# A change to a kernel

A Trainium2 kernel in Tile for eight cores. Each change is traced through the code before it is run; then its result is given, and at the end why.

## The inputs

From the reference program:

~~~python
kernel_name = 'mk_decoder_preln_d1_seqx_r4_683c66'
~~~

The reference program's inputs, by name, type and shape, before any split over the cores:

~~~text
x: bfloat16 [32, 128, 256]
ctx_1024: bfloat16 [32, 128, 256]
L0_attn_Wq: bfloat16 [256, 256]
L0_attn_bq: bfloat16 [256]
L0_attn_Wk: bfloat16 [256, 256]
L0_attn_bk: bfloat16 [256]
L0_attn_Wv: bfloat16 [256, 256]
L0_attn_bv: bfloat16 [256]
L0_attn_Wo: bfloat16 [256, 256]
L0_attn_bo: bfloat16 [256]
L0_xattn_Wq: bfloat16 [256, 256]
L0_xattn_Wk: bfloat16 [256, 256]
L0_xattn_Wv: bfloat16 [256, 256]
L0_ffn_w1_w: bfloat16 [1024, 256]
L0_ffn_w1_s: bfloat16 [1024]
L0_ffn_w2_w: bfloat16 [1024, 256]
L0_ffn_w2_s: bfloat16 [1024]
L0_ffn_h1_w: bfloat16 [1024, 1024]
L0_ffn_h1_s: bfloat16 [1024]
L0_ffn_h2_w: bfloat16 [1024, 1024]
L0_ffn_h2_s: bfloat16 [1024]
L0_ffn_w3_w: bfloat16 [256, 1024]
L0_ffn_w3_s: bfloat16 [256]
~~~

## The kernel

This version passes the check below. Parts that the changes do not touch are left out, as marked.

~~~python
from contextlib import ExitStack
from concourse import mybir
F32 = mybir.dt.float32
BF16 = mybir.dt.bfloat16
ACT = mybir.ActivationFunctionType
ALU = mybir.AluOpType
AX = mybir.AxisListType
ENG = mybir.EngineType
GROUPS = [list(range(8))]
EIGHT = ("core_a", "core_b", "hbm")
NB = 4
def input_shard_spec():
    rows = (EIGHT, None)
    vec = (EIGHT,)
    return {
# ... lines 16 to 19 left out
        "L0_ffn_h1_w": rows,
        "L0_ffn_h2_w": rows,
        "L0_ffn_w3_w": rows,
        "L0_ffn_w1_s": vec,
        "L0_ffn_w2_s": vec,
        "L0_ffn_h1_s": vec,
# ... lines 26 to 45 stand in the diff
        self.rels, self.slot, self.t = 0, None, None
# ... lines 47 to 138 stand in the diff
                    cost += 108
                rows = o.rows
# ... lines 141 to 172 stand in the diff
        for d in o.deps:
            if d.eng != o.eng:
                t = max(t, d.end + (0 if d.eng == "X" else 350 if d.eng == "WIRE" or o.eng == "WIRE" else 190))
            elif o.eng not in ("PE", "WIRE"):
                t = max(t, d.end + 125)
        return t
def kernel(tc, ins, outs):
# ... lines 180 to 183 left out
    def idle(slot, n):
        t = pp.tile([128, 512], F32, name="idle", tag=f"p{slot}", bufs=1)
        for _ in range(n):
            pe.matmul(t[:, 0:128], lhsT=zeros["w"][:], rhs=zeros["w"][:], start=True, stop=True)
    plan = Plan(idle)
    op = plan.op
    with ExitStack() as stack:
# ... lines 191 to 198 left out
        class Buf:
            def __init__(self, shape, dtype, name, bufs):
                self.args = (shape, dtype, name, bufs)
                self.t = None
            def __getitem__(self, k):
                if self.t is None:
                    shape, dtype, name, bufs = self.args
# ... lines 206 to 213 left out
        bias = single([128, 3, 256], BF16, "bias")
# ... lines 215 to 223 left out
        x_bf = single([128, NB, 256], BF16, "x_bf")
        ctx_bf = single([128, NB, 256], BF16, "ctx_bf")
        wnat, nat, came = {}, {}, {}
# ... lines 227 to 243 left out
        bo = single([128, 256], BF16, "bo")
# ... lines 245 to 251 left out
        bv = single([128, 256], BF16, "bv")
# ... lines 253 to 268 left out
        v1 = [single([128, 16, 17], BF16, f"v1_{b}") for b in range(NB)]
        v2 = [single([128, 16, 17], BF16, f"v2_{b}") for b in range(NB)]
        negm = [single([128, 4, 32], BF16, f"negm{i}") for i in range(2 * NB)]
        def mk_band():
# ... lines 273 to 275 left out
        def mk_par():
            dve.tensor_reduce(out=par[:], in_=band[:].rearrange("p j a d -> p a j d"), axis=AX.XY, op=ALU.add)
            dve.tensor_scalar(out=parq[:], in0=par[:], scalar1=0.25, scalar2=None, op0=ALU.mult)
        def mk_causal():
# ... lines 280 to 282 left out
        def mk_ones():
            for t in v1 + v2:
                pool.memset(t[:, :, 16:17], 1.0)
        def mk_sel(j):
            def f():
                if j == 0:
                    pool.memset(esel[:], 0.0)
                pool.affine_select(out=esel[:], in_=esel[:], compare_op=ALU.not_equal, fill=1.0,
                                   base=-32 * j, pattern=[[-1, 4], [0, 128]], channel_multiplier=1)
            return f
        def mk_negm():
# ... lines 294 to 325 stand in the diff
        h1a = single([128, 8, 8, 128], BF16, "h1_all")
        h2m = single([128, 8, 128], BF16, "h2_mine")
        h2a = single([128, 8, 8, 128], BF16, "h2_all")
        w3m = single([128, 8, 32], BF16, "w3_mine")
        w3a = single([128, 8, 8, 32], BF16, "w3_all")
        y = single([128, NB, 256], BF16, "y")
# ... lines 332 to 339 left out
        link, landed = {}, []
        def open_link():
            link["cc"] = stack.enter_context(
                tc.collective(replica_groups=GROUPS, shared_outs=[d for d, _ in shared], sems=len(shared)))
        def send(i):
            cc = link["cc"]
# ... lines 346 to 353 stand in the diff
                if extra is None:
# ... lines 355 to 366 stand in the diff
                        for kb in range(2):
                            c = (w * 2 + kb) * 128
# ... lines 369 to 392 stand in the diff
            rs = Buf([128, 1], F32, "rs", 4)
            xn = Buf([128, 256], BF16, "xn", 4)
            def stats():
                dve.bn_stats(out=st[:], in_=src)
            def aggr():
                dve.bn_aggr(out=mv[:], in_=st[:])
            def eps():
                dve.tensor_scalar(out=ve[:], in0=mv[:, 1:2], scalar1=1e-5, scalar2=None, op0=ALU.add)
            def rstd():
                pool.tensor_tensor(out=rs[:], in0=ve[:], in1=halfneg[:], op=ALU.pow)
# ... lines 403 to 421 stand in the diff
                          start=(kb == 0), stop=(kb == 1 and bi is None))
            if bi is not None:
                pe.matmul(ps[:, 0:256], lhsT=ones[:], rhs=bias[:, bi, :], start=False, stop=True)
        def chan_major(ps, col, xT, w, bi=None):
            for mb in range(2):
                dst = ps[:, col + mb * 128 : col + mb * 128 + 128]
                for kb in range(2):
                    pe.matmul(dst, lhsT=w(kb, mb), rhs=xT[:, kb, :],
                              start=(kb == 0), stop=(kb == 1 and bi is None))
                if bi is not None:
                    pe.matmul(dst, lhsT=bias[:, bi, mb * 128 : mb * 128 + 128], rhs=ones[:], start=False, stop=True)
        def plain(n):
# ... lines 434 to 441 stand in the diff
                chan_major(bk, 0, cT, plain("xattn_Wk"))
            def even():
                (dve.tensor_scalar_mul if ("kT", b) in ON_DVE else act.mul)(flat(kT[:, b, 0]), bk[:, 0:256], 0.25)
            def odd():
                if ("kT1", b) in ON_DVE:
                    dve.tensor_scalar(out=flat(kT[:, b, 1]), in0=bk[:, 0:256], scalar1=parq[:, 1:2], scalar2=None, op0=ALU.mult)
                else:
                    act.mul(out=flat(kT[:, b, 1]), in_=bk[:, 0:256], mul=parq[:, 1:2])
# ... lines 450 to 463 stand in the diff
                    if first:
                        psum(o)
                    for blk in range(2):
                        for pr in range(2):
                            h, c = blk * 8 + j * 2 + pr, (blk * 2 + pr) * 128
                            pe.matmul(o[:, h * 17 : h * 17 + 17], lhsT=pts[j][:, c : c + 128],
                                      rhs=v[:, h, :], start=True, stop=True)
# ... lines 471 to 484 stand in the diff
            qm = Buf([128, 2, 128], BF16, "qm", 3)
            def mqk():
                psum(q)
                chan_major(q, 0, xT, plain("attn_Wq"), 0)
                chan_major(q, 256, xT, plain("attn_Wk"), 1)
            def mv():
                psum(sv)
                tok_major(sv, xT, "attn_Wv", 2 if V_BIAS[b] == "e" else None)
            def vadd(eng, src):
                return lambda: eng.tensor_tensor(out=v1[b][:, :, 0:16], in0=heads(src()), in1=heads(bv[:]), op=ALU.add)
            def phi():
                dve.scalar_tensor_tensor(out=flat(qk[:]), in0=e[:], scalar=1.0, in1=q[:], op0=ALU.min, op1=ALU.max)
            def odd():
                if b in ODD_ACT:
# ... lines 499 to 520 stand in the diff
                    for p in range(2):
                        for j in range(4):
                            if blk == 0 and p == 0:
                                psum(sb[j])
                            g = slice(32 * j, 32 * j + (32 if p else 16))
                            c = (blk * 2 + p) * 128
# ... lines 527 to 537 stand in the diff
                return lambda: act.copy(out=flat(pts[j][:]), in_=sb[j][:])
            def on_sbuf(j):
                return lambda: dve.tensor_tensor(out=flat(pts[j][:]), in0=flat(pts[j][:]), in1=flat(causal[:]), op=ALU.mult)
            def on_pool(j):
                return lambda: pool.affine_select(out=pts[j][:], in_=pts[j][:], compare_op=ALU.is_ge, fill=0.0,
                                                  base=0, pattern=[[0, 4], [1, 128]], channel_multiplier=-1)
            done = {}
            for how in "pds":
                for j in range(4):
# ... lines 547 to 559 stand in the diff
                def __init__(self, p):
# ... lines 561 to 568 stand in the diff
            def floor():
                dve.tensor_scalar(out=den[:], in0=hv(o)[:, :, 16:17], scalar1=1e-6, scalar2=None, op0=ALU.add)
            def inv():
                dve.reciprocal(out=rec[:], in_=den[:])
# ... lines 573 to 605 stand in the diff
                    for p in range(2):
                        for j in range(4):
                            if blk == 0 and p == 0:
                                psum(sb[j])
                            g = slice(32 * j, 32 * j + (32 if p else 16))
# ... lines 611 to 623 stand in the diff
                    return lambda: dve.tensor_reduce(out=nm[:, j, 0:4], in_=sb[j][:].rearrange("p (s k) -> p s k", s=4),
                                                     axis=AX.X, op=ALU.max, negate=True)
                tb = Bank("mm", BF16)
                nmT = Buf([128, 128], BF16, "nmT", 3)
                def mt():
                    psum(tb)
                    pe.transpose(tb[:, 0:128], flat(nm[:]), ident[:])
                def scores():
# ... lines 632 to 638 left out
                def shift():
                    for s in range(4):
                        for j in js:
                            g = slice(32 * j, 32 * j + 32)
                            pe.matmul(ab[j][:, s * 128 : s * 128 + 128], lhsT=esel[g, s, :], rhs=nmT[g, :],
# ... lines 644 to 660 stand in the diff
                dve.reciprocal(out=rec[:], in_=hv(o)[:, :, 16:17])
            def norm():
                dve.tensor_tensor(out=heads(ao[:]), in0=hv(o)[:, :, 0:16],
                                  in1=rec[:].broadcast_to([128, 16, 16]), op=ALU.mult)
# ... lines 665 to 675 stand in the diff
            hB = single([128, 8, 128], BF16, f"hB{b}")
# ... lines 677 to 683 stand in the diff
                    psum(ps)
                    for i in range(2):
                        for w in range(2):
                            c = (w * 2 + i) * 128
                            for kb in range(2):
                                pe.matmul(ps[:, c : c + 128], lhsT=fa[:, m0 + i, w, kb, :], rhs=x3T[:, b, kb, :],
                                          start=(kb == 0), stop=(kb == 1))
                def half():
                    dve.scalar_tensor_tensor(out=flat(t[:]), in0=flat(g[:]), scalar=1.0, in1=ps[:, 0:256],
                                             op0=ALU.add, op1=ALU.mult)
                def gate():
                    dve.tensor_tensor(out=flat(hA[:, m0 : m0 + 2, :]), in0=ps[:, 256:512], in1=flat(t[:]), op=ALU.mult)
                def up():
# ... lines 697 to 711 stand in the diff
                    def mm(k0, ps=ps, m0=m0):
                        def fn():
                            if k0 == 0:
                                psum(ps)
                            for i in range(4):
                                for kb in (k0, k0 + 1):
                                    pe.matmul(ps[:, i * 128 : i * 128 + 128], lhsT=wa[:, m0 + i, kb, :], rhs=src[:, kb, :],
                                              start=(kb == 0 and i == 0), stop=(kb == 7 and i == 3))
                        return fn
                    def gelu(ps=ps, m0=m0):
# ... lines 722 to 734 stand in the diff
                    def fn():
                        if k0 == 0:
                            psum(ps)
                        for kb in range(k0, k1):
                            pe.matmul(ps[:, 0 : c1 - c0], lhsT=hC[:, kb, :], rhs=w3a[:, c0 // 32 : c1 // 32, kb, :],
                                      start=(kb == 0), stop=(kb == 7))
                    return fn
                def add(ps=ps, c0=c0, c1=c1):
                    dve.tensor_tensor(out=y[:, b, c0:c1], in0=ps[:, 0 : c1 - c0], in1=x2[:, b, c0:c1], op=ALU.add)
                def give(i=i, c0=c0, c1=c1):
                    send(4 + b + i)
# ... lines 746 to 756 stand in the diff
        prep("attn_Wo", "Wo")
        prep("xattn_Wk", "xWk")
        prep("xattn_Wv", "xWv")
        prep("xattn_Wq", "xWq")
# ... lines 761 to 763 left out
        for b in range(NB):
            kr, vr = ctx_side(b)
            x3.append(attn2(b, attn1(b), kr, vr))
# ... lines 767 to 771 stand in the diff
~~~

## The check

Each version is built for the chip and then run in the instruction-level simulator with its race detector on. The run must end, and the outputs must be finite and agree with the reference within bounds. A version can fail by a data race, a semaphore race, a deadlock, NaN or inf, wrong values, a read of memory that it has not written, or a refusal by the build. The simulator fills memory that was never written with NaN and refuses most reads of bytes that still belong to an earlier tile. Tile gives a tile its slot at its first write; tiles of one tag take their slots in the order in which the code first writes them, while other ready work may be reordered; a deadlock over slots is found when the kernel is built.

## Change 1, to the kernel above

~~~diff
--- before.py
+++ after.py
@@ -26,20 +26,42 @@
         "L0_ffn_h2_s": vec,
         "L0_ffn_w3_s": vec,
     }
-STAGGER = 12000
-SWITCH, ROWS = 3000, 0
-ORDER = {}
-for _n in ("ln1", "qk", "v1", "s1", "mask1", "pv1", "o1", "ln2", "q2", "l2", "max2", "st2", "exp2", "pv2", "ln3",
-           "ctxk", "ctxv", "silu", "h1", "h2", "w3", "fw"):
-    ORDER.update({(_n, _b): 0 for _b in range(NB)})
-ORDER.update({_n: 0 for _n in ("Wq", "Wk", "Wv", "Wo", "xWk", "xWv", "xWq")})
-ON_DVE = {"Wq"}
-MASKS = ["ddps"] * NB
-X2_POOL = set()
-GATE_POOL = set()
-V_BIAS = ["e"] * NB
-ODD_ACT = set()
+ON_DVE = {
+    ("aT", 2), ("cT", 1), ("kT1", 0), ("kT1", 3), ("nmT", 0), ("nmT", 2), ("nmT", 3), ("q2", 2), ("q2", 3),
+    ("x3T", 1), ("x3T", 2), ("xT1", 1), ("xT2", 0), ("xT2", 3), "Wo", "Wv", "xWv",
+}
+MASKS = ["dspp", "dppp", "dppp", "dppp"]
+X2_POOL = {1}
+GATE_POOL = {(0, 0), (0, 2), (1, 0), (1, 2), (2, 0), (2, 2), (3, 0), (3, 2)}
+V_BIAS = ["e", "p", "e", "e"]
+ODD_ACT = {2}
 HALVES = set()
+SEQUENCE = [
+    9, 0, 2, 1, 3, 52, 53, 12, 54, 130, 55, 10, 131, 13, 132, 14, 56, 133, 11, 209, 57, 134, 58, 210, 135, 211, 59,
+    212, 136, 287, 45, 288, 137, 213, 60, 15, 8, 289, 46, 63, 61, 7, 138, 141, 162, 62, 214, 142, 139, 64, 65, 240,
+    215, 66, 18, 24, 67, 71, 16, 143, 216, 72, 25, 68, 17, 69, 140, 74, 26, 30, 217, 70, 75, 144, 73, 145, 27, 218,
+    83, 76, 77, 150, 220, 78, 28, 146, 79, 31, 151, 29, 80, 148, 40, 147, 81, 221, 152, 82, 149, 20, 19, 84, 21, 5,
+    219, 153, 85, 154, 155, 32, 156, 6, 222, 86, 223, 47, 157, 290, 87, 22, 158, 226, 88, 123, 159, 89, 23, 124,
+    160, 291, 33, 125, 90, 161, 318, 292, 34, 224, 49, 91, 48, 227, 92, 228, 230, 93, 225, 163, 94, 229, 164, 293,
+    95, 127, 35, 96, 202, 4, 126, 50, 100, 203, 294, 51, 99, 231, 232, 204, 295, 97, 233, 234, 36, 206, 98, 205, 37,
+    165, 101, 103, 235, 102, 236, 166, 104, 167, 237, 298, 38, 168, 105, 296, 280, 39, 238, 107, 239, 109, 169, 281,
+    241, 106, 297, 282, 242, 108, 110, 284, 111, 170, 283, 243, 112, 299, 300, 113, 301, 171, 244, 128, 114, 302,
+    172, 245, 115, 41, 304, 303, 116, 207, 306, 246, 117, 129, 118, 308, 173, 119, 285, 42, 247, 307, 286, 174, 120,
+    175, 208, 309, 310, 43, 248, 179, 305, 121, 44, 122, 177, 249, 311, 363, 178, 358, 366, 176, 364, 368, 359, 365,
+    361, 312, 182, 369, 360, 180, 370, 181, 372, 362, 313, 371, 183, 367, 314, 373, 381, 184, 374, 250, 187, 375,
+    382, 251, 185, 383, 315, 186, 384, 252, 385, 253, 188, 316, 254, 189, 190, 376, 256, 377, 255, 378, 317, 379,
+    257, 319, 380, 258, 191, 260, 259, 320, 261, 192, 391, 193, 264, 321, 392, 194, 322, 393, 323, 324, 195, 394,
+    262, 196, 386, 325, 263, 197, 326, 198, 266, 387, 265, 327, 328, 395, 199, 388, 329, 267, 268, 200, 269, 389,
+    201, 270, 401, 271, 390, 272, 406, 402, 404, 415, 403, 407, 409, 411, 405, 408, 416, 273, 396, 412, 410, 274,
+    397, 275, 413, 276, 330, 414, 331, 419, 335, 420, 398, 421, 333, 399, 424, 417, 400, 425, 418, 277, 426, 332,
+    427, 334, 278, 422, 428, 279, 336, 454, 423, 337, 444, 455, 449, 456, 445, 447, 458, 446, 450, 452, 338, 448,
+    451, 459, 339, 429, 460, 453, 342, 461, 430, 457, 431, 432, 343, 467, 341, 468, 340, 469, 433, 344, 345, 346,
+    347, 470, 348, 349, 434, 350, 435, 471, 351, 436, 352, 353, 437, 354, 462, 438, 355, 463, 464, 465, 356, 439,
+    466, 440, 357, 501, 441, 487, 442, 502, 497, 443, 503, 488, 490, 492, 489, 498, 477, 491, 499, 493, 495, 472,
+    494, 504, 473, 496, 500, 510, 511, 474, 505, 506, 507, 508, 478, 509, 479, 520, 521, 515, 516, 480, 475, 481,
+    512, 476, 513, 482, 514, 483, 522, 484, 517, 485, 518, 486, 523, 519, 524, 530, 525, 526, 531, 527, 532, 528,
+    533, 529, 534,
+]
 class Bank:
     def __init__(self, kind, dtype=F32):
         self.kind, self.dtype = kind, dtype
@@ -47,92 +69,46 @@
     def __getitem__(self, k):
         return self.t[k]
 class Op:
-    def __init__(self, eng, cost, fn, deps, prio, acq, rel, table, rows):
-        self.eng, self.cost, self.fn, self.deps, self.prio = eng, cost, fn, deps, prio
+    def __init__(self, eng, cost, fn, deps, acq, rel, table, rows):
+        self.eng, self.cost, self.fn, self.deps = eng, cost, fn, deps
         self.acq, self.rel, self.table, self.rows = acq, rel, table, rows
-        self.end, self.due = None, 0
+        self.end = None
 class Plan:
     KINDS = {"mm": (0, 1, 2, 3), "f": (2, 3, 0, 1), "s": (4, 5, 6, 7)}
     def __init__(self, idle):
         self.ops = []
         self.idle = idle
-    def op(self, eng, cost, fn, deps=(), prio=0, acq=(), rel=(), table=None, rows=False):
-        o = Op(eng, cost, fn, [d for d in deps if d is not None], (prio, len(self.ops)), list(acq), list(rel), table, rows)
+    def op(self, eng, cost, fn, deps=(), acq=(), rel=(), table=None, rows=False):
+        o = Op(eng, cost, fn, [d for d in deps if d is not None], list(acq), list(rel), table, rows)
         for b in o.rel:
             b.rels += 1
         self.ops.append(o)
         return o
     def at(self, t):
-        o = Op("X", 0, None, [], (0, 0), [], [], None, False)
+        o = Op("X", 0, None, [], [], [], None, False)
         o.end = t
         return o
-    def order(self):
+    def order(self, sequence):
         free = {e: 0.0 for e in ("PE", "ACT", "DVE", "POOL", "WIRE")}
         slot_free = [0.0] * 8
         table, rows = "exp", False
         s_left = sum(1 for o in self.ops if any(b.kind == "s" for b in o.acq))
-        f_begun = False
         out = []
-        users = {}
-        for o in reversed(self.ops):
-            o.way = o.cost + 190 + max(getattr(o, "way", 0), o.due)
-            for d in o.deps:
-                d.way = max(getattr(d, "way", 0), o.way)
-        for o in self.ops:
-            o.prio = (o.prio[0] - o.way, o.prio[1])
-            o.missing = 0
-            for d in o.deps:
-                if d.eng != "X":
-                    o.missing += 1
-                    users.setdefault(id(d), []).append(o)
-        ready = [o for o in self.ops if o.missing == 0]
-        for o in ready:
-            o.after = self.after(o)
-        def slots_for(banks):
-            pick, t = [], 0.0
-            for b in banks:
-                allowed = list(self.KINDS[b.kind])
-                if b.kind == "f" and s_left == 0:
-                    allowed += self.KINDS["s"]
-                allowed = [i for i in allowed if i not in pick]
-                if not allowed:
-                    return None, None
-                i = min(allowed, key=lambda i: slot_free[i])
-                if slot_free[i] == float("inf"):
-                    return None, None
-                pick.append(i)
-                t = max(t, slot_free[i])
-            return pick, t
-        while ready:
-            best = {}
-            for o in ready:
-                t = max(free[o.eng], o.after)
-                pick = []
-                if o.acq:
-                    pick, tb = slots_for(o.acq)
-                    if pick is None:
-                        continue
-                    t = max(t, tb + 190)
-                best.setdefault(o.eng, []).append((t, o, pick))
-            choice = None
-            for e, cand in best.items():
-                t0 = min(c[0] for c in cand)
-                now = [c for c in cand if c[0] <= t0 + 60]
-                c = min(now, key=lambda c: self.rank(c[1], table, rows))
-                soon = [h for h in cand if h[1].prio < c[1].prio and t0 + 60 < h[0] < c[0] + c[1].cost - 60 and h[0] < t0 + 350]
-                if soon:
-                    h = min(soon, key=lambda h: self.rank(h[1], table, rows))
-                    c = min((x for x in now if x[0] + x[1].cost <= h[0] + 60), key=lambda x: self.rank(x[1], table, rows), default=h)
-                if choice is None or c[0] < choice[0]:
-                    choice = c
-            t, o, pick = choice
+        for i in sequence:
+            o = self.ops[i]
+            t, pick = max(free[o.eng], self.after(o)), []
+            for b in o.acq:
+                allowed = self.KINDS[b.kind] + (self.KINDS["s"] if b.kind == "f" and s_left == 0 else ())
+                pick.append(min((i for i in allowed if i not in pick), key=lambda i: slot_free[i]))
+                t = max(t, slot_free[pick[-1]] + 190)
+            assert t < float("inf"), "no bank"
             cost = o.cost
             if o.eng == "PE":
                 begun = max(free["PE"], 700)
                 n = int((t - begun - 50) / 107 if t < 5000 else (t - begun - 100) * 0.85 / 66)
                 unused = [i for i in range(8) if i not in pick and slot_free[i] <= begun]
                 if n > 0 and unused:
-                    out.append(Op("PE", 0, lambda n=n, i=unused[0]: self.idle(i, n), [], 0, [], [], None, False))
+                    out.append(lambda n=n, i=unused[0]: self.idle(i, n))
                 if t < 5000:
                     cost *= 1.62
                 if o.rows and not rows:
@@ -141,32 +117,19 @@
             if o.table and o.table != table:
                 cost += 1283
                 table = o.table
-            o.start = t
             o.end = t + cost
             free[o.eng] = o.end
             for b, i in zip(o.acq, pick):
                 b.slot, b.done = i, 0.0
                 slot_free[i] = float("inf")
-                f_begun = f_begun or b.kind == "f"
-            if any(b.kind == "s" for b in o.acq):
-                s_left -= 1
+            s_left -= any(b.kind == "s" for b in o.acq)
             for b in o.rel:
                 b.rels -= 1
                 b.done = max(b.done, o.end)
                 if b.rels == 0:
                     slot_free[b.slot] = b.done
-            ready.remove(o)
-            for u in users.get(id(o), ()):
-                u.missing -= 1
-                if u.missing == 0:
-                    u.after = self.after(u)
-                    ready.append(u)
-            out.append(o)
+            out.append(o.fn)
         return out
-    @staticmethod
-    def rank(o, table, rows):
-        late = SWITCH if o.table and o.table != table else ROWS if o.rows and not rows else 0
-        return o.prio[0] + late, o.prio[1]
     @staticmethod
     def after(o):
         t = 0.0
@@ -294,32 +257,31 @@
             for b in range(NB):
                 for t in negm[2 * b : 2 * b + (2 if b in HALVES else 1)]:
                     pool.memset(t[:], 0.0)
-        c_band = op("POOL", 1057, mk_band, prio=0)
-        c_par = op("DVE", 399, mk_par, [c_band], prio=0)
-        c_causal = op("POOL", 1165, mk_causal, prio=0)
-        c_ones = op("POOL", 568, mk_ones, [c_causal], prio=0)
-        c_sel = [op("POOL", 579 if j else 1165, mk_sel(j), [plan.at(7000)], prio=0) for j in range(4)]
-        c_negm = op("POOL", 540 + 135 * len(HALVES), mk_negm, [plan.at(7000)], prio=0)
+        c_band = op("POOL", 1057, mk_band)
+        c_par = op("DVE", 399, mk_par, [c_band])
+        c_causal = op("POOL", 1165, mk_causal)
+        c_ones = op("POOL", 568, mk_ones, [c_causal])
+        c_sel = [op("POOL", 579 if j else 1165, mk_sel(j), [plan.at(7000)]) for j in range(4)]
+        c_negm = op("POOL", 540 + 135 * len(HALVES), mk_negm, [plan.at(7000)])
         wT, wready = {}, {}
-        def evac(key, prio, n, dst, src, deps, rel, half=False):
+        def evac(key, n, dst, src, deps, rel, half=False):
             if key in ON_DVE:
                 cost = (n / 1.92 if half else n / 0.96) + 66
-                return op("DVE", cost, lambda: dve.tensor_copy(out=dst(), in_=src()), deps, prio, rel=rel)
-            return op("ACT", n / 1.2 + 51, lambda: act.copy(out=dst(), in_=src()), deps, prio, rel=rel)
+                return op("DVE", cost, lambda: dve.tensor_copy(out=dst(), in_=src()), deps, rel=rel)
+            return op("ACT", n / 1.2 + 51, lambda: act.copy(out=dst(), in_=src()), deps, rel=rel)
         def flat(t):
             return t.rearrange("p a b -> p (a b)")
         def prep(n, key):
             wT[n] = single([128, 2, 256], BF16, n + "T")
             b = Bank("mm", BF16)
-            prio = ORDER[key]
             def mm():
                 psum(b)
                 for kb in range(2):
                     for mb in range(2):
                         c = kb * 256 + mb * 128
                         pe.transpose(b[:, c : c + 128], wnat[n][:, mb, kb * 128 : kb * 128 + 128], ident[:])
-            t = op("PE", 264, mm, [came[n]], prio, acq=[b])
-            wready[n] = evac(key, prio, 512, lambda: flat(wT[n][:]), lambda: b[:, 0:512], [t], [b], True)
+            t = op("PE", 264, mm, [came[n]], acq=[b])
+            wready[n] = evac(key, 512, lambda: flat(wT[n][:]), lambda: b[:, 0:512], [t], [b], True)
         fm = single([128, 2, 2, 128], BF16, "w12_mine")
         fa = single([128, 8, 2, 2, 128], BF16, "w12_all")
         h1m = single([128, 8, 128], BF16, "h1_mine")
@@ -346,8 +308,8 @@
             d, s = shared[i]
             inc = cc.remote_dma_broadcast_einops(d, s, remote_sem=cc.sems[i], repeat="R p f -> S p R f")
             cc.wait_inc(cc.sems[i], inc, acquire=[d])
-        c_link = op("POOL", 200, open_link, prio=0)
-        def scaled(n, prio, extra=None):
+        c_link = op("POOL", 200, open_link)
+        def scaled(n, extra=None):
             t, s = nat[n]
             o = single(list(t.shape), BF16, n + "sc")
             def f():
@@ -355,12 +317,11 @@
                     dve.tensor_scalar(out=o[:], in0=t[:], scalar1=s[:], scalar2=None, op0=ALU.mult)
                 else:
                     dve.tensor_scalar(out=o[:], in0=t[:], scalar1=s[:], scalar2=extra, op0=ALU.mult, op1=ALU.mult)
-            return o, op("DVE", 129 + t.shape[1] * 0.261, f, [came[n]], prio)
+            return o, op("DVE", 129 + t.shape[1] * 0.261, f, [came[n]])
         def ffn_weight(i):
             b = Bank("mm", BF16)
-            prio = ORDER["fw", i]
             if i == 0:
-                srcs = [scaled("w1", prio, 0.5), scaled("w2", prio)]
+                srcs = [scaled("w1", 0.5), scaled("w2")]
                 def mm():
                     psum(b)
                     for w, (o, _) in enumerate(srcs):
@@ -369,24 +330,24 @@
                             pe.transpose(b[:, c : c + 128], o[:, kb * 128 : kb * 128 + 128], ident[:])
                 cols, dst = 512, shared[0][1]
             else:
-                srcs = [scaled(("h1", "h2", "w3")[i - 1], prio)]
+                srcs = [scaled(("h1", "h2", "w3")[i - 1])]
                 p = 32 if i == 3 else 128
                 cols, dst = 8 * p, shared[i][1]
                 def mm():
                     psum(b)
                     for kb in range(8):
                         pe.transpose(b[:, kb * p : kb * p + p], srcs[0][0][:, kb * 128 : kb * 128 + 128], ident[0:p, 0:p])
-            t = op("PE", 260 if i == 0 else 500, mm, [o for _, o in srcs], prio, acq=[b])
-            e = evac(("fw", i), prio, cols, lambda: dst, lambda: b[:, 0:cols], [t], [b], True)
-            g = op("POOL", 100, lambda: send(i), [e, c_link], prio)
-            landed.append(op("WIRE", cols * 5.69, lambda: None, [g], prio))
+            t = op("PE", 260 if i == 0 else 500, mm, [o for _, o in srcs], acq=[b])
+            e = evac(("fw", i), cols, lambda: dst, lambda: b[:, 0:cols], [t], [b], True)
+            g = op("POOL", 100, lambda: send(i), [e, c_link])
+            landed.append(op("WIRE", cols * 5.69, lambda: None, [g]))
         x1 = single([128, NB, 256], F32, "x1")
         x2 = single([128, NB, 256], F32, "x2")
         kT = single([128, NB, 2, 2, 128], BF16, "kT")
         x3T = single([128, NB, 2, 128], BF16, "x3T")
         def heads(t):
             return t.rearrange("p (h d) -> p h d", h=16)
-        def layernorm(src, deps, prio, cost=323):
+        def layernorm(src, deps, cost=323):
             st = Buf([128, 6], F32, "st", 4)
             mv = Buf([128, 2], F32, "mv", 4)
             ve = Buf([128, 1], F32, "ve", 4)
@@ -403,19 +364,19 @@
             def norm():
                 dve.tensor_scalar(out=xn[:], in0=src, scalar1=mv[:, 0:1], scalar2=rs[:],
                                   op0=ALU.subtract, op1=ALU.mult)
-            a = op("DVE", 335, stats, deps, prio)
-            a = op("DVE", 75, aggr, [a], prio)
-            a = op("DVE", 70, eps, [a], prio)
-            r = op("POOL", 505, rstd, [a], prio - 60)
-            return xn, op("DVE", cost, norm, [r], prio)
-        def flip(src, ready, dst, prio, key):
+            a = op("DVE", 335, stats, deps)
+            a = op("DVE", 75, aggr, [a])
+            a = op("DVE", 70, eps, [a])
+            r = op("POOL", 505, rstd, [a])
+            return xn, op("DVE", cost, norm, [r])
+        def flip(src, ready, dst, key):
             b = Bank("mm", BF16)
             def mm():
                 psum(b)
                 for kb in range(2):
                     pe.transpose(b[:, kb * 128 : kb * 128 + 128], src[:, kb * 128 : kb * 128 + 128], ident[:])
-            t = op("PE", 130, mm, ready, prio, acq=[b])
-            return evac(key, prio, 256, dst, lambda: b[:, 0:256], [t], [b], True)
+            t = op("PE", 130, mm, ready, acq=[b])
+            return evac(key, 256, dst, lambda: b[:, 0:256], [t], [b], True)
         def tok_major(ps, xT, w, bi=None):
             for kb in range(2):
                 pe.matmul(ps[:, 0:256], lhsT=xT[:, kb, :], rhs=wT[w][:, kb, :],
@@ -434,8 +395,7 @@
             return lambda kb, mb: wT[n][:, kb, mb * 128 : mb * 128 + 128]
         def ctx_side(b):
             cT = Buf([128, 2, 128], BF16, "cT", 3)
-            pk, pw = ORDER["ctxk", b], ORDER["ctxv", b]
-            f = flip(ctx_bf[:, b, :], [came["ctx"]], lambda: flat(cT[:]), min(pk, pw), ("cT", b))
+            f = flip(ctx_bf[:, b, :], [came["ctx"]], lambda: flat(cT[:]), ("cT", b))
             bk, bv = Bank("mm"), Bank("mm")
             def mk():
                 psum(bk)
@@ -450,14 +410,15 @@
             def mv():
                 psum(bv)
                 tok_major(bv, cT, "xattn_Wv")
-            t = op("PE", 264, mk, [f, wready["xattn_Wk"]], pk, acq=[bk])
-            k = [op("DVE", 335, even, [t], pk, rel=[bk]) if ("kT", b) in ON_DVE else op("ACT", 264, even, [t], pk, rel=[bk]),
-                 op("DVE", 394, odd, [t, c_par], pk, rel=[bk]) if ("kT1", b) in ON_DVE
-                 else op("ACT", 357, odd, [t, c_par], pk, rel=[bk])]
-            t = op("PE", 264, mv, [f, wready["xattn_Wv"]], pw, acq=[bv])
-            v = evac(("v2", b), pw, 256, lambda: v2[b][:, :, 0:16], lambda: heads(bv[:, 0:256]), [t, c_ones], [bv])
+            t = op("PE", 264, mk, [f, wready["xattn_Wk"]], acq=[bk])
+            k = [op("DVE", 335, even, [t], rel=[bk]) if ("kT", b) in ON_DVE
+                 else op("ACT", 264, even, [t], rel=[bk]),
+                 op("DVE", 394, odd, [t, c_par], rel=[bk]) if ("kT1", b) in ON_DVE
+                 else op("ACT", 357, odd, [t, c_par], rel=[bk])]
+            t = op("PE", 264, mv, [f, wready["xattn_Wv"]], acq=[bv])
+            v = evac(("v2", b), 256, lambda: v2[b][:, :, 0:16], lambda: heads(bv[:, 0:256]), [t, c_ones], [bv])
             return k, v
-        def pv(pts, ready, extra, v, prio):
+        def pv(pts, ready, extra, v):
             o = Bank("mm")
             def mm(j, first):
                 def fn():
@@ -471,14 +432,14 @@
                 return fn
             ts = []
             for i, j in enumerate(ready):
-                ts.append(op("PE", 86, mm(j, i == 0), [ready[j], extra] + ts[-1:], prio, acq=[o] if i == 0 else ()))
+                ts.append(op("PE", 86, mm(j, i == 0), [ready[j], extra] + ts[-1:], acq=[o] if i == 0 else ()))
             return o, ts[-1]
         def hv(o):
             return o[:, 0:272].rearrange("p (h e) -> p h e", e=17)
         def attn1(b):
-            xn, r = layernorm(x_bf[:, b, :], [came["x"]], ORDER["ln1", b], 256)
+            xn, r = layernorm(x_bf[:, b, :], [came["x"]], 256)
             xT = Buf([128, 2, 128], BF16, "xT", 4)
-            f = flip(xn, [r], lambda: flat(xT[:]), ORDER["ln1", b], ("xT1", b))
+            f = flip(xn, [r], lambda: flat(xT[:]), ("xT1", b))
             q, sv = Bank("mm"), Bank("mm")
             e = Buf([128, 512], BF16, "e", 2)
             qk = Buf([128, 4, 128], BF16, "qk", 3)
@@ -499,22 +460,21 @@
                     act.mul(out=qm[:], in_=qk[:, 0:2, :], mul=par[:, 1:2])
                 else:
                     dve.tensor_scalar(out=qm[:], in0=qk[:, 0:2, :], scalar1=par[:, 1:2], scalar2=None, op0=ALU.mult)
-            prio = ORDER["qk", b]
-            t = op("PE", 792, mqk, [f, wready["attn_Wq"], wready["attn_Wk"], came["bias"]], prio, acq=[q])
+            t = op("PE", 792, mqk, [f, wready["attn_Wq"], wready["attn_Wk"], came["bias"]], acq=[q])
             x = op("ACT", 571, lambda: act.activation(out=e[:], in_=q[:], func=ACT.Exp, bias=minus[:]),
-                   [t], prio, table="exp")
-            ph = op("DVE", 602, phi, [x], prio, rel=[q])
-            ph = op("ACT", 400, odd, [ph, c_par], prio) if b in ODD_ACT else op("DVE", 196, odd, [ph, c_par], prio)
-            pw = ORDER["v1", b]
-            t = op("PE", 393 if V_BIAS[b] == "e" else 264, mv, [f, wready["attn_Wv"]], pw, acq=[sv])
+                   [t], table="exp")
+            ph = op("DVE", 602, phi, [x], rel=[q])
+            ph = (op("ACT", 400, odd, [ph, c_par]) if b in ODD_ACT
+                  else op("DVE", 196, odd, [ph, c_par]))
+            t = op("PE", 393 if V_BIAS[b] == "e" else 264, mv, [f, wready["attn_Wv"]], acq=[sv])
             if V_BIAS[b] == "e":
-                vr = evac(("v1", b), pw, 256, lambda: v1[b][:, :, 0:16], lambda: heads(sv[:, 0:256]), [t, c_ones], [sv])
+                vr = evac(("v1", b), 256, lambda: v1[b][:, :, 0:16], lambda: heads(sv[:, 0:256]), [t, c_ones], [sv])
             elif V_BIAS[b] == "v":
-                vr = op("DVE", 335, vadd(dve, lambda: sv[:, 0:256]), [t, c_ones, came["bo"]], pw, rel=[sv])
+                vr = op("DVE", 335, vadd(dve, lambda: sv[:, 0:256]), [t, c_ones, came["bo"]], rel=[sv])
             else:
                 vb = Buf([128, 256], BF16, "vb", 2)
-                vr = evac(("v1", b), pw, 256, lambda: vb[:], lambda: sv[:, 0:256], [t], [sv])
-                vr = op("POOL", 623, vadd(pool, lambda: vb[:]), [vr, c_ones, came["bo"]], pw)
+                vr = evac(("v1", b), 256, lambda: vb[:], lambda: sv[:, 0:256], [t], [sv])
+                vr = op("POOL", 623, vadd(pool, lambda: vb[:]), [vr, c_ones, came["bo"]])
             sb = [Bank("s") for j in range(4)]
             def ms(blk):
                 def fn():
@@ -527,11 +487,9 @@
                             pe.matmul(sb[j][:, c : c + 128], lhsT=qk[g, 2 + blk, :],
                                       rhs=qm[g, blk, :] if p else qk[g, blk, :], start=True, stop=True)
                 return fn
-            prio = ORDER["s1", b]
-            t = op("PE", 132, ms(0), [ph], prio, acq=sb, rows=True)
-            t = op("PE", 132, ms(1), [t], prio, rows=True)
+            t = op("PE", 132, ms(0), [ph], acq=sb, rows=True)
+            t = op("PE", 132, ms(1), [t], rows=True)
             pts = [Buf([128, 4, 128], BF16, "pt", 12) for j in range(4)]
-            prio = ORDER["mask1", b]
             def on_dve(j):
                 return lambda: dve.tensor_tensor(out=flat(pts[j][:]), in0=sb[j][:], in1=flat(causal[:]), op=ALU.mult)
             def on_act(j):
@@ -547,13 +505,13 @@
                     if MASKS[b][j] != how:
                         continue
                     if how == "d":
-                        done[j] = op("DVE", 602, on_dve(j), [t, c_causal], prio, rel=[sb[j]])
+                        done[j] = op("DVE", 602, on_dve(j), [t, c_causal], rel=[sb[j]])
                         continue
-                    c = op("ACT", 478, on_act(j), [t], prio, rel=[sb[j]])
+                    c = op("ACT", 478, on_act(j), [t], rel=[sb[j]])
                     if how == "p":
-                        done[j] = op("POOL", 579, on_pool(j), [c], prio - 55)
+                        done[j] = op("POOL", 579, on_pool(j), [c])
                     else:
-                        done[j] = op("DVE", 335, on_sbuf(j), [c, c_causal], prio)
+                        done[j] = op("DVE", 335, on_sbuf(j), [c, c_causal])
             ranks = sorted(range(4), key=lambda j: "dps".index(MASKS[b][j]))
             done = {j: done[j] for j in ranks}
             class Flat:
@@ -561,8 +519,7 @@
                     self.p = p
                 def __getitem__(self, k):
                     return flat(self.p[:])[k]
-            prio = ORDER["pv1", b]
-            o, t = pv([Flat(p) for p in pts], done, vr, v1[b], prio)
+            o, t = pv([Flat(p) for p in pts], done, vr, v1[b])
             den = Buf([128, 16, 1], F32, "den", 2)
             rec = Buf([128, 16, 1], F32, "rec", 2)
             ao = Buf([128, 256], BF16, "ao", 3)
@@ -573,33 +530,31 @@
             def norm():
                 dve.tensor_tensor(out=heads(ao[:]), in0=hv(o)[:, :, 0:16],
                                   in1=rec[:].broadcast_to([128, 16, 16]), op=ALU.mult)
-            n = op("DVE", 81, floor, [t], prio)
-            n = op("DVE", 169, inv, [n], prio)
-            n = op("DVE", 335, norm, [n], prio, rel=[o])
+            n = op("DVE", 81, floor, [t])
+            n = op("DVE", 169, inv, [n])
+            n = op("DVE", 335, norm, [n], rel=[o])
             aT = Buf([128, 2, 128], BF16, "aT", 3)
-            prio = ORDER["o1", b]
-            f = flip(ao, [n], lambda: flat(aT[:]), prio, ("aT", b))
+            f = flip(ao, [n], lambda: flat(aT[:]), ("aT", b))
             w = Bank("mm")
             def mo():
                 psum(w)
                 tok_major(w, aT, "attn_Wo")
             xr = op("POOL", 623, lambda: pool.tensor_tensor(out=x1[:, b, :], in0=x_bf[:, b, :], in1=bo[:], op=ALU.add),
-                    [r, came["bo"]], ORDER["ln1", b] + 5)
-            t = op("PE", 264, mo, [f, wready["attn_Wo"]], prio, acq=[w])
+                    [r, came["bo"]])
+            t = op("PE", 264, mo, [f, wready["attn_Wo"]], acq=[w])
             return op("DVE", 335, lambda: dve.tensor_tensor(out=x1[:, b, :], in0=w[:, 0:256], in1=x1[:, b, :], op=ALU.add),
-                      [t, xr], prio, rel=[w])
+                      [t, xr], rel=[w])
         def attn2(b, ready, kr, vr):
-            xn, r = layernorm(x1[:, b, :], [ready], ORDER["ln2", b])
+            xn, r = layernorm(x1[:, b, :], [ready])
             xT = Buf([128, 2, 128], BF16, "xT", 4)
-            f = flip(xn, [r], lambda: flat(xT[:]), ORDER["ln2", b], ("xT2", b))
+            f = flip(xn, [r], lambda: flat(xT[:]), ("xT2", b))
             qb = Bank("mm")
             q = Buf([128, 2, 128], BF16, "q2", 3)
             def mq():
                 psum(qb)
                 chan_major(qb, 0, xT, plain("xattn_Wq"))
-            prio = ORDER["q2", b]
-            t = op("PE", 264, mq, [f, wready["xattn_Wq"]], prio, acq=[qb])
-            qr = evac(("q2", b), prio, 256, lambda: flat(q[:]), lambda: qb[:, 0:256], [t], [qb])
+            t = op("PE", 264, mq, [f, wready["xattn_Wq"]], acq=[qb])
+            qr = evac(("q2", b), 256, lambda: flat(q[:]), lambda: qb[:, 0:256], [t], [qb])
             sb = [Bank("s") for j in range(4)]
             def ml(blk):
                 def fn():
@@ -611,13 +566,11 @@
                             c = (blk * 2 + p) * 128
                             pe.matmul(sb[j][:, c : c + 128], lhsT=q[g, blk, :], rhs=kT[g, b, p, blk, :], start=True, stop=True)
                 return fn
-            prio = ORDER["l2", b]
-            t = op("PE", 132, ml(0), [qr] + kr, prio, acq=sb, rows=True)
-            t = op("PE", 132, ml(1), [t], prio, rows=True)
+            t = op("PE", 132, ml(0), [qr] + kr, acq=sb, rows=True)
+            t = op("PE", 132, ml(1), [t], rows=True)
             parts = [(0, 1), (2, 3)] if b in HALVES else [(0, 1, 2, 3)]
             ab = [Bank("s") for j in range(4)]
             pts = [Buf([128, 512], BF16, "pt2", 12) for j in range(4)]
-            prio = ORDER["max2", b]
             def cross(js, nm):
                 rows = slice(32 * js[0], 32 * js[-1] + 32)
                 def mx(j):
@@ -644,17 +597,16 @@
                                       start=False, stop=(s == 3))
                 def ex(j):
                     return lambda: act.activation(out=pts[j][:], in_=ab[j][:], func=ACT.Exp)
-                m = [op("DVE", 598, mx(j), [t, c_negm], ORDER["max2", b], rel=[sb[j]]) for j in js]
-                u = op("PE", 66, mt, m, ORDER["max2", b], acq=[tb])
-                nr = evac(("nmT", b), ORDER["max2", b], 128, lambda: nmT[rows, :], lambda: tb[rows, 0:128], [u], [tb], True)
-                u = op("PE", 264 if len(js) == 4 else 200, scores, m, ORDER["st2", b], acq=[ab[j] for j in js], rows=True)
-                u = op("PE", 264 if len(js) == 4 else 172, shift, [u, nr] + c_sel, ORDER["st2", b], rows=True)
-                return {j: op("ACT", 478, ex(j), [u], ORDER["exp2", b], rel=[ab[j]], table="exp") for j in js}
+                m = [op("DVE", 598, mx(j), [t, c_negm], rel=[sb[j]]) for j in js]
+                u = op("PE", 66, mt, m, acq=[tb])
+                nr = evac(("nmT", b), 128, lambda: nmT[rows, :], lambda: tb[rows, 0:128], [u], [tb], True)
+                u = op("PE", 264 if len(js) == 4 else 200, scores, m, acq=[ab[j] for j in js], rows=True)
+                u = op("PE", 264 if len(js) == 4 else 172, shift, [u, nr] + c_sel, rows=True)
+                return {j: op("ACT", 478, ex(j), [u], rel=[ab[j]], table="exp") for j in js}
             done = {}
             for i, js in enumerate(parts):
                 done.update(cross(js, negm[b * 2 + i]))
-            prio = ORDER["pv2", b]
-            o, t = pv(pts, done, vr, v2[b], prio)
+            o, t = pv(pts, done, vr, v2[b])
             rec = Buf([128, 16, 1], F32, "rec", 2)
             ao = Buf([128, 256], F32, "ao2", 2)
             def inv():
@@ -665,11 +617,12 @@
             def add():
                 eng = pool if b in X2_POOL else dve
                 eng.tensor_tensor(out=x2[:, b, :], in0=ao[:], in1=x1[:, b, :], op=ALU.add)
-            n = op("DVE", 165, inv, [t], prio)
-            n = op("DVE", 335, norm, [n], prio, rel=[o])
-            n = op("POOL", 650, add, [n], prio - 60) if b in X2_POOL else op("DVE", 335, add, [n], prio)
-            xn, r = layernorm(x2[:, b, :], [n], ORDER["ln3", b])
-            return flip(xn, [r], lambda: flat(x3T[:, b]), ORDER["ln3", b], ("x3T", b))
+            n = op("DVE", 165, inv, [t])
+            n = op("DVE", 335, norm, [n], rel=[o])
+            n = (op("POOL", 650, add, [n]) if b in X2_POOL
+                 else op("DVE", 335, add, [n]))
+            xn, r = layernorm(x2[:, b, :], [n])
+            return flip(xn, [r], lambda: flat(x3T[:, b]), ("x3T", b))
         outv = out.rearrange("(r b) s d -> b s r d", r=8)
         def ffn(b, ready):
             hA = single([128, 8, 128], BF16, f"hA{b}")
@@ -677,7 +630,6 @@
             hC = hA
             def silu(m0):
                 ps = Bank("f")
-                prio = ORDER["silu", b]
                 g = Buf([128, 2, 128], F32, "g", 3)
                 t = Buf([128, 2, 128], F32, "t", 3)
                 def mm():
@@ -697,15 +649,15 @@
                     act.copy(out=flat(u[:]), in_=ps[:, 256:512])
                 def gate_pool():
                     pool.tensor_tensor(out=flat(hA[:, m0 : m0 + 2, :]), in0=flat(u[:]), in1=flat(t[:]), op=ALU.mult)
-                a = op("PE", 528, mm, [ready, landed[0]], prio, acq=[ps])
-                h = op("ACT", 264, lambda: act.activation(out=flat(g[:]), in_=ps[:, 0:256], func=ACT.Tanh), [a], prio)
-                h = op("DVE", 335, half, [h], prio, rel=[ps])
+                a = op("PE", 528, mm, [ready, landed[0]], acq=[ps])
+                h = op("ACT", 264, lambda: act.activation(out=flat(g[:]), in_=ps[:, 0:256], func=ACT.Tanh), [a])
+                h = op("DVE", 335, half, [h], rel=[ps])
                 if (b, m0) in GATE_POOL:
                     u = Buf([128, 2, 128], F32, "u", 3)
-                    c = op("ACT", 264, up, [a], prio, rel=[ps])
-                    return op("POOL", 650, gate_pool, [h, c], prio - 50)
-                return op("DVE", 335, gate, [h], prio, rel=[ps])
-            def layer(wa, src, deps, dst, prio, there):
+                    c = op("ACT", 264, up, [a], rel=[ps])
+                    return op("POOL", 650, gate_pool, [h, c])
+                return op("DVE", 335, gate, [h], rel=[ps])
+            def layer(wa, src, deps, dst, there):
                 done = []
                 for m0 in (0, 4):
                     ps = Bank("f")
@@ -722,13 +674,12 @@
                         act.activation(out=flat(dst[:, m0 : m0 + 4, :]), in_=ps[:], func=ACT.Gelu)
                     t = None
                     for i in range(4):
-                        t = op("PE", 528, mm(2 * i), [t, deps[i], there], prio, acq=[ps] if i == 0 else ())
-                    done.append(op("ACT", 478, gelu, [t], prio, rel=[ps], table="gelu"))
+                        t = op("PE", 528, mm(2 * i), [t, deps[i], there], acq=[ps] if i == 0 else ())
+                    done.append(op("ACT", 478, gelu, [t], rel=[ps], table="gelu"))
                 return [done[0], done[0], done[1], done[1]]
             d = [silu(m0) for m0 in range(0, 8, 2)]
-            d = layer(h1a, hA, d, hB, ORDER["h1", b], landed[1])
-            d = layer(h2a, hB, d, hC, ORDER["h2", b], landed[2])
-            prio = ORDER["w3", b]
+            d = layer(h1a, hA, d, hB, landed[1])
+            d = layer(h2a, hB, d, hC, landed[2])
             for i, (c0, c1) in enumerate([(0, 128), (128, 256)] if b == NB - 1 else [(0, 256)]):
                 ps = Bank("f")
                 def mm(k0, k1, ps=ps, c0=c0, c1=c1):
@@ -746,11 +697,11 @@
                     if c1 == 256:
                         sp.dma_start(out=outv[b], in_=every[b][:])
                 n = c1 - c0
-                t = op("PE", n * 2.06, mm(0, 4), [d[0], landed[3]], prio, acq=[ps])
-                t = op("PE", n * 2.06, mm(4, 8), [t, d[2]], prio)
-                t = op("DVE", 66 + n / 0.96, add, [t], prio, rel=[ps])
-                g = op("POOL", 100, give, [t], prio)
-                op("WIRE", n * 5.69, lambda: None, [g], prio).due = (NB - 1 - b) * STAGGER
+                t = op("PE", n * 2.06, mm(0, 4), [d[0], landed[3]], acq=[ps])
+                t = op("PE", n * 2.06, mm(4, 8), [t, d[2]])
+                t = op("DVE", 66 + n / 0.96, add, [t], rel=[ps])
+                g = op("POOL", 100, give, [t])
+                op("WIRE", n * 5.69, lambda: None, [g])
         prep("attn_Wq", "Wq")
         prep("attn_Wk", "Wk")
         prep("attn_Wv", "Wv")
@@ -767,5 +718,5 @@
         for b in range(NB):
             ffn(b, x3[b])
         with tc.manual_schedule(engines={ENG.PE, ENG.Activation, ENG.DVE, ENG.Pool}):
-            for o in plan.order():
-                o.fn()
+            for issue in plan.order(SEQUENCE):
+                issue()
~~~

### Trace

1. The diff, hunk by hunk.
   - Constants: `ON_DVE`, `MASKS`, `X2_POOL`, `GATE_POOL`, `V_BIAS` and `ODD_ACT` get new values. `ORDER`, `STAGGER`, `SWITCH`, `ROWS` go, and a literal `SEQUENCE` arrives.
   - `Op` and `Plan.op`: `prio` and `due` go.
   - `order`: the ready-list scheduler is replaced by a walk over `SEQUENCE`, with PSUM slots still picked through `slot_free`. It returns functions instead of Ops.
   - `rank` goes.
   - Constant ops (`c_band` to `c_negm`, `c_link`): the priority argument is removed. They touch `band`, `par`, `causal`, `esel` and `negm`, among others.
   - `evac`, `prep`, `scaled`, `ffn_weight`, `layernorm`, `flip`, `ctx_side`, `pv`, `attn1`, `attn2`, `ffn`: the priority argument is removed. Tags and shapes are unchanged.
   - The last lines call `issue()` for each function.

2. Numbering of the ops. Creation order gives 0 `c_band`, 1 `c_par`, 2 `c_causal`, 3 `c_ones`, 4 to 7 `c_sel[0..3]`, 8 `c_negm`, 9 `c_link`. Seven `prep` calls of two ops give 10 to 23. The four FFN weights give 6+5+5+5 = 21 ops, 24 to 44, if the hidden lines call `ffn_weight` for 0 to 3. Batch 0 then has `ctx_side` at 45 to 51, `attn1` at 52 to 85 and `attn2` at 86 to 122. Batch 1 has 123 to 201, one more op because `V_BIAS[1]` is "p". Batch 2 has 202 to 279 and batch 3 has 280 to 357. The FFNs have 43 ops each for batches 0 to 2 (358 to 486), and the last has 48 (487 to 534). The total is 535 and the largest number in `SEQUENCE` is 534, so the numbering is confirmed for these settings.

3. Declared dependencies. Does the walk meet a `d.end` of None?
   - The start is `9, 0, 2, 1, 3, 52, 53, 12, 54, 130, 55, 10`: 1 follows 0, 3 follows 2, and 53 to 55 follow 52.
   - 59 (`mqk`, batch 0) comes after 58, 11 and 13.
   - 63 (`mv`) comes after 15.
   - In the middle, 381 stands before 376. It is the first matmul of the second half of `layer`, needing only `deps[0]` = 362 and `landed[1]` = 34, and both precede it.
   - At the end, `530, 525, 526, 531, 527, 532, 528, 533` keeps each pair in order, and send 528 precedes 533, which holds the final DMA.

   These samples hold.

4. Banks. Does `assert t < float("inf"), "no bank"` fire?
   - In the opening stretch, the mm banks live just after 137 are Wv, q of batch 0, the ctx flip and q of batch 1. That is four, the full set 0 to 3.
   - 15 and 46 release two before 63 takes another, so the opening closes without the assertion.
   - For the s banks, 65 takes 4 to 7; 67, 71, 69 and 72 release them, and all four stand before 144.

5. New engine choices.
   - `up` copies PSUM to `u` on ScalarE, and `gate_pool` then reads only `u` and `t`, both in SBUF.
   - The "p" value bias path has `evac` write `vb` and GpSimd read `vb` and `bv`.
   - The x2 add on GpSimd reads `ao` and `x1`, again SBUF.

   The Trainium skill's PSUM page says that GpSimd cannot access PSUM; none of these operands lies there. `act.mul` with `par[:, 1:2]` is a per-partition scale, which ScalarE takes. These choices are legal.

6. Rotating buffers. `pt` has 12 slots and 16 allocations. The thirteenth comes with batch 3 (ops 302 onward), long after the batch 0 readers 74 to 77. `e` has 2 slots: the third writer, 217, follows 61, and the fourth, 295, follows 139. No slot cycle appears in these tags.

7. Undeclared order among ops. `order` checks only `o.deps`, so ops that share a buffer without a declared dependency rely on their place in the list. The four ops of `c_sel` are such a case: `op("POOL", 579 if j else 1165, mk_sel(j), [plan.at(7000)])`. Their only dependency is a time marker, yet `mk_sel` holds
   `if j == 0: pool.memset(esel[:], 0.0)` followed by
   `pool.affine_select(out=esel[:], in_=esel[:], ...)` for every j.
   The memset therefore belongs to op 4 alone, while 5, 6 and 7 read the whole of `esel`.

8. Where do 4 to 7 stand in `SEQUENCE`?
   - 7: `15, 8, 289, 46, 63, 61, 7, 138`.
   - 5: `20, 19, 84, 21, 5`.
   - 6: `156, 6, 222`.
   - 4: `163, 94, 229, 164, 293, 95, 127, 35, 96, 202, 4, 126`.

   The order is 7, 5, 6, 4. The old scheduler put op 4 first: its cost of 1165 against 579 gave it a larger `way`, hence a smaller priority number, with the same time marker on all four.

9. Tracing the new order.
   - Op 7 (j = 3) issues `affine_select` with `in_=esel[:]` when no printed instruction has written `esel`. With `not_equal` and fill 1.0 it changes only the places where p − 96 − s is 0 and passes the rest of the input through, so it reads the entire unwritten tile.
   - Op 5 (j = 1) and op 6 (j = 2) read and rewrite the same contents.
   - Op 4 clears everything and sets only rows p = s, for s from 0 to 3.

   Could Tile move the memset forward? The list runs inside `tc.manual_schedule` covering Pool, and dependencies follow the order written, so a later memset is an overwrite after the reads. Nothing places it before them.

10. Could `esel` be initialised elsewhere? Its declaration is in lines left out. The memset in the j = 0 branch is the only initialisation printed, and it would be pointless if another existed. That remains the one unseen way out of the unwritten read.

11. Consequence downstream. `shift` uses `lhsT=esel[g, s, :]` with g = 32j to 32j+32. After op 4 the rows for j = 1, 2, 3 are zero, so those heads get no maximum subtracted. Softmax does not change under such a shift, so while the logits stay moderate the outputs could remain finite and close. The NaN contents are also wiped by op 4 before 104 uses `esel`. So the final values need not show the fault; the read itself, at op 7, is the failure, and it comes first.

12. Weighing. The declared graph, banks, rotations and operands hold wherever sampled. The fault on every schedule is op 7 reading all of `esel` before the memset of op 4, and the same list order governs all eight cores. Ranked first is a read of never-written memory. A NaN seen on the way is the second form of the same event, and wrong values from the missing shift are less likely. The forecast is a refusal over the unwritten read of `esel`.

Verdict before the run: it reads memory that it has not written, or goes out of bounds (chance of passing: 13 in 100).

### Result

The version read memory that it had not written, or went out of bounds.

~~~text
concourse.bass_interp.WorkerFailure: Worker process crashed during simulation: 1 (exit code 1), 2 (exit code 1), 3 (exit code 1), 4 (exit code 1), 5 (exit code 1), 6 (exit code 1), 7 (exit code 1), 8 (exit code 1)
Worker 1 raised RuntimeError: Attempt to read data for sbuf tensor esel_170 (id: 38) accessed memory that's uninitialized
(The other workers' errors are in this exception's `raised`, and on stderr.)
~~~

## Trying a fix

Steps 7 to 9 found it. The message's `esel_170` is the tile `esel`, read uninitialized by op 7's `affine_select` because `SEQUENCE` puts 7 ahead of op 4, which alone holds the memset. A repair must put 4 first among 4 to 7; exchanging the two numbers does that.

~~~diff
--- before.py
+++ after.py
@@ -39,10 +39,10 @@
 SEQUENCE = [
     9, 0, 2, 1, 3, 52, 53, 12, 54, 130, 55, 10, 131, 13, 132, 14, 56, 133, 11, 209, 57, 134, 58, 210, 135, 211, 59,
-    212, 136, 287, 45, 288, 137, 213, 60, 15, 8, 289, 46, 63, 61, 7, 138, 141, 162, 62, 214, 142, 139, 64, 65, 240,
+    212, 136, 287, 45, 288, 137, 213, 60, 15, 8, 289, 46, 63, 61, 4, 138, 141, 162, 62, 214, 142, 139, 64, 65, 240,
     215, 66, 18, 24, 67, 71, 16, 143, 216, 72, 25, 68, 17, 69, 140, 74, 26, 30, 217, 70, 75, 144, 73, 145, 27, 218,
     83, 76, 77, 150, 220, 78, 28, 146, 79, 31, 151, 29, 80, 148, 40, 147, 81, 221, 152, 82, 149, 20, 19, 84, 21, 5,
     219, 153, 85, 154, 155, 32, 156, 6, 222, 86, 223, 47, 157, 290, 87, 22, 158, 226, 88, 123, 159, 89, 23, 124,
     160, 291, 33, 125, 90, 161, 318, 292, 34, 224, 49, 91, 48, 227, 92, 228, 230, 93, 225, 163, 94, 229, 164, 293,
-    95, 127, 35, 96, 202, 4, 126, 50, 100, 203, 294, 51, 99, 231, 232, 204, 295, 97, 233, 234, 36, 206, 98, 205, 37,
+    95, 127, 35, 96, 202, 7, 126, 50, 100, 203, 294, 51, 99, 231, 232, 204, 295, 97, 233, 234, 36, 206, 98, 205, 37,
     165, 101, 103, 235, 102, 236, 166, 104, 167, 237, 298, 38, 168, 105, 296, 280, 39, 238, 107, 239, 109, 169, 281,
     241, 106, 297, 282, 242, 108, 110, 284, 111, 170, 283, 243, 112, 299, 300, 113, 301, 171, 244, 128, 114, 302,
~~~

The order becomes 4, 5, 6, 7, so the memset precedes every read of `esel`, and 7 still precedes the first `shift`, op 104. Each number still occurs once. The modelled Pool times move, so `order` may pick other free banks or counts of idle matmuls, but the releases keep their order. Rotations such as `rec` with two slots were only sampled, and a deadlock hidden there is the remaining risk; it weighs little. Chance of passing: 87 in 100.

The patched version passed the check.

The run confirms that with 4 first the check passes; it was not run on a chip. The exchange cures the fault and adds no dependency. It moves op 7 to a later place. "A repair must put 4 first among 4 to 7" is too strong: clearing `esel` in whichever of them runs first would also do. `c_sel` still declares no edge from op 4 to 5, 6 and 7, so another list can bring the fault back.

## Why change 1 failed

The deciding rule is the check's own: most reads of memory that was never written, this `affine_select`'s among them, are refused, and a memset later in the order written cannot pass a read before it. `mk_sel` was the same in the first kernel. There `order` ranked by `way`, and the cost of 1165 against 579 put op 4 ahead.

On a chip (not run) op 4 would wipe the earlier contents before `shift` reads `esel`, yet only the j = 0 ones would remain. Three of four row groups would lose their max subtraction; whether `Exp` stays in range is not settled.

The trace in hindsight. The forecast before the run of the change was right, and steps 7 to 9 decided it. Recounted and correct: 535 ops, the batch ranges, `shift` at 104, `pt` with 12 slots for 16 buffers, and p − 96 − s for j = 3.

Step 10 left open the declaration of `esel`, which is left out; the result settles that no earlier write had filled what was read. Step 2 assumed hidden calls of `ffn_weight`, which the total supports. The missing shift of step 11 cannot occur in the patched version, where 5, 6 and 7 follow 4 and precede 104. That step's guess that the outputs could stay close was not tested.

To carry over. When a computed priority order is replaced by a literal issue list, check every pair of ops that share a buffer without a declared dependency, above all where one branch alone initialises what the others read in place.
